# Hand-synchronised two-layer GNN block (graph convolution, then masked eight-head attention), software-pipelined over 32 batches

A Trainium2 kernel in raw Bass, reviewed for correctness before it was run.

## The reference

~~~python
import numpy as np
import jax
import jax.numpy as jnp
def _softmax(x, axis=-1):
    return jax.nn.softmax(x, axis=axis)
def _gelu(x):
    return jax.nn.gelu(x, approximate=True)
def _silu(x):
    return jax.nn.silu(x)
def _sigmoid(x):
    return jax.nn.sigmoid(x)
def _layernorm(x, axis=-1, eps=1e-05):
    m = jnp.mean(x, axis=axis, keepdims=True)
    v = jnp.var(x, axis=axis, keepdims=True)
    return (x - m) / jnp.sqrt(v + eps)
def _scatter_add(tgt, idx, src, axis=0):
    return tgt.at[idx].add(src)
def _segment_sum(src, seg, n):
    return jax.ops.segment_sum(src, seg, n)
kernel_name = 'mk_adj_preln_d2_adj_r2_ae43e3'
def setup_inputs(seed: int=0):
    np.random.seed(seed)
    _w = jnp.asarray
    def _rec_inputs():
        import jax
        import jax.numpy as jnp
        _gk = jax.random.key(seed)
        x = -0.0003929 + 0.9999 * jax.random.normal(jax.random.fold_in(_gk, 1), (32, 256, 256), jnp.float32)
        _a = jax.random.bernoulli(jax.random.fold_in(_gk, 2), 0.0625, (256, 256))
        _a = jnp.logical_or(_a, jnp.swapaxes(_a, -1, -2))
        _a = jnp.logical_or(_a, jnp.eye(256, dtype=bool))
        _af = _a.astype(jnp.float32)
        _af = _af * jax.random.uniform(jax.random.fold_in(_gk, 3), (256, 256), jnp.float32, 0.05, 1)
        adj = _af
        return (x, adj)
    x, adj = _rec_inputs()
    def _L0_gnn_setup():
        import jax, jax.numpy as jnp
        import numpy as np
        B, N, D, O = (8, 2048, 256, 256)
        key = jax.random.key(seed)
        k1, k2, k3, k4 = jax.random.split(key, 4)
        x = jax.random.normal(k1, (B, N, D), dtype=jnp.float32)
        adj = jax.random.uniform(k2, (N, N), dtype=jnp.float32)
        weight = jax.random.normal(k3, (D, O), dtype=jnp.float32) * 0.02
        bias = jax.random.normal(k4, (O,), dtype=jnp.float32) * 0.02
        return {'x': x, 'adj': adj, 'weight': weight, 'bias': bias}
    _L0_gnn_all = _L0_gnn_setup()
    _L0_gnn_in = {k: v for k, v in _L0_gnn_all.items() if k in ('weight', 'bias')}
    del _L0_gnn_all
    def _L1_gnn_setup():
        import jax, jax.numpy as jnp
        import numpy as np
        B, N, D, H = (4, 1024, 256, 8)
        HD = D // H
        key = jax.random.key(seed)
        ks = jax.random.split(key, 10)
        x = jax.random.normal(ks[0], (B, N, D), dtype=jnp.float32)
        adj = (jax.random.uniform(ks[1], (N, N)) < 0.1).astype(jnp.float32)
        s = 1.0 / np.sqrt(D)
        Wq = jax.random.normal(ks[2], (D, D), dtype=jnp.float32) * s
        Wk = jax.random.normal(ks[3], (D, D), dtype=jnp.float32) * s
        Wv = jax.random.normal(ks[4], (D, D), dtype=jnp.float32) * s
        Wo = jax.random.normal(ks[5], (D, D), dtype=jnp.float32) * s
        bq = jnp.zeros((D,), jnp.float32)
        bk = jnp.zeros((D,), jnp.float32)
        bv = jnp.zeros((D,), jnp.float32)
        bo = jnp.zeros((D,), jnp.float32)
        return {'x': x, 'adj': adj, 'Wq': Wq, 'bq': bq, 'Wk': Wk, 'bk': bk, 'Wv': Wv, 'bv': bv, 'Wo': Wo, 'bo': bo}
    _L1_gnn_all = _L1_gnn_setup()
    _L1_gnn_in = {k: v for k, v in _L1_gnn_all.items() if k in ('Wq', 'bq', 'Wk', 'bk', 'Wv', 'bv', 'Wo', 'bo')}
    del _L1_gnn_all
    return {'x': x, 'adj': adj, 'L0_gnn_weight': _L0_gnn_in['weight'], 'L0_gnn_bias': _L0_gnn_in['bias'], 'L1_gnn_Wq': _L1_gnn_in['Wq'], 'L1_gnn_bq': _L1_gnn_in['bq'], 'L1_gnn_Wk': _L1_gnn_in['Wk'], 'L1_gnn_bk': _L1_gnn_in['bk'], 'L1_gnn_Wv': _L1_gnn_in['Wv'], 'L1_gnn_bv': _L1_gnn_in['bv'], 'L1_gnn_Wo': _L1_gnn_in['Wo'], 'L1_gnn_bo': _L1_gnn_in['bo']}
def reference(x, adj, L0_gnn_weight, L0_gnn_bias, L1_gnn_Wq, L1_gnn_bq, L1_gnn_Wk, L1_gnn_bk, L1_gnn_Wv, L1_gnn_bv, L1_gnn_Wo, L1_gnn_bo):
    import jax
    import jax.numpy as jnp
    def _L0_gnn_ref(x, adj, weight, bias):
        import jax, jax.numpy as jnp
        import numpy as np
        B, N, D, O = (8, 2048, 256, 256)
        y = jnp.einsum('nm,bmd->bnd', adj, x)
        out = jnp.einsum('bnd,do->bno', y, weight) + bias
        return out
    def _L1_gnn_ref(x, adj, Wq, bq, Wk, bk, Wv, bv, Wo, bo):
        import jax, jax.numpy as jnp
        import numpy as np
        B, N, D, H = (4, 1024, 256, 8)
        HD = D // H
        b, n, d = x.shape
        q = (x @ Wq + bq).reshape(b, n, H, HD)
        k = (x @ Wk + bk).reshape(b, n, H, HD)
        v = (x @ Wv + bv).reshape(b, n, H, HD)
        scores = jnp.einsum('bqhd,bkhd->bhqk', q, k) / jnp.sqrt(jnp.float32(HD))
        scores = scores + (1.0 - adj)[None, None, :, :] * -1000000000.0
        attn = jax.nn.softmax(scores, axis=-1)
        out = jnp.einsum('bhqk,bkhd->bqhd', attn, v).reshape(b, n, d)
        return out @ Wo + bo
    h = jnp.maximum(_layernorm(x, axis=-1), 0.0)
    x = x + _L0_gnn_ref(h, adj, L0_gnn_weight, L0_gnn_bias)
    h = jnp.maximum(_layernorm(x, axis=-1), 0.0)
    x = x + _L1_gnn_ref(h, adj, L1_gnn_Wq, L1_gnn_bq, L1_gnn_Wk, L1_gnn_bk, L1_gnn_Wv, L1_gnn_bv, L1_gnn_Wo, L1_gnn_bo)
    return x
_drawn_inputs = setup_inputs
def setup_inputs(seed=0):
    import zlib
    import numpy as np
    out = dict(_drawn_inputs(seed))
    spreads = {'L1_gnn_bq': (0.0, 0.1),
     'L1_gnn_bk': (0.0, 0.1),
     'L1_gnn_bv': (0.0, 0.1),
     'L1_gnn_bo': (0.0, 0.1)}
    factors = {'L0_gnn_bias': 7.125}
    for name, (base, spread) in spreads.items():
        noise = np.random.default_rng([zlib.crc32(name.encode()), seed]).standard_normal(out[name].shape)
        drawn = base * np.exp(spread * noise) if base else spread * noise
        out[name] = jnp.asarray(drawn.astype(out[name].dtype))
    for name, factor in factors.items():
        out[name] = (out[name] * factor).astype(out[name].dtype)
    return out
~~~

## The kernel

A first version; none has passed the check yet.

The kernel fuses both pre-norm layers for all 32 batches and keeps the adjacency, mask and weights resident in SBUF. Each engine runs its own stream of steps. At step b, batch b is in softmax and transposes, b+1 in its Q/K/V projections, b+2 in the graph convolution, and b-1 in its output projection and store. Scores use a high/low float32r split of q and k, stacked to a contraction of 128, so that one fast matmul gives nearly fp32 products. Counting semaphores order everything, with targets computed from the batch number; four unrolled steps precede the loop and five follow it.

~~~python
import math
from contextlib import ExitStack
import concourse.bass as bass
from concourse import mybir
class Batch:
    def __init__(self, i, u):
        self.i, self.u = i, u
    def plus(self, d):
        return Batch(self.i + (self.u + d) // 2, (self.u + d) % 2)
    @property
    def par(self):
        return self.u
    def index(self):
        return 2 * self.i + self.u
    def count(self, per, k):
        return self.i * (2 * per) + (self.u * per + k)
    def turn(self, per, k):
        return self.i * per + k
def wait(eng, sem, value):
    if isinstance(value, int) and value <= 0:
        return
    eng.wait_ge(sem, value)
def gnn_attention_kernel(nc, x, adj, w0, b0, wq, bq, wk, bk, wv, bv, wo, bo, out):
    f32, f32r = mybir.dt.float32, mybir.dt.float32r
    ALU = mybir.AluOpType
    ACT = mybir.ActivationFunctionType
    B, N, D = x.shape
    P = 128
    C = N // P
    K = D // P
    H = 8
    HD = D // H
    G = 2
    HG = H // G
    J = HG
    S_BANKS = 3
    LAST = B - 1
    SCALE = -1.0 / math.sqrt(HD)
    FAR = 1.0e9
    EPS = 1e-5
    BIG = 3.0e38
    with ExitStack() as ctx:
        def sb(name, shape, dt=f32):
            return ctx.enter_context(nc.sbuf_tensor(name, shape, dt))
        def sem(name):
            return ctx.enter_context(nc.semaphore(name))
        ident = sb("ident", [P, P])
        neghalf = sb("neghalf", [P, C])
        minus_one = sb("minus_one", [P, C])
        eps = sb("eps", [P, C])
        adj_nat = sb("adj_nat", [P, C, N])
        adj_t = sb("adj_t", [P, C, N])
        far = sb("far", [P, C, N])
        w0_sb = sb("w0_sb", [P, K, D])
        wq_sb = sb("wq_sb", [P, K, D])
        wk_sb = sb("wk_sb", [P, K, D])
        wv_sb = sb("wv_sb", [P, K, D])
        wo_sb = sb("wo_sb", [P, K, D])
        wqs = sb("wqs", [P, K, G, J * HD])
        wks = sb("wks", [P, K, G, J * HD])
        b0_bc = sb("b0_bc", [P, D])
        c_bc = sb("c_bc", [P, D])
        bo_bc = sb("bo_bc", [P, D])
        bv_col = sb("bv_col", [P, K])
        bq_col = sb("bq_col", [P, G])
        bqs = sb("bqs", [P, G])
        bk_col = sb("bk_col", [P, G])
        xt = sb("xt", [P, 2, C, D])
        xb = sb("xb", [P, 2, C, D])
        st0 = sb("st0", [P, C, 6])
        mv0 = sb("mv0", [P, C, 2])
        ve0 = sb("ve0", [P, 2, C])
        rs0 = sb("rs0", [P, C])
        nb0 = sb("nb0", [P, C])
        st1 = sb("st1", [P, C, 6])
        mv1 = sb("mv1", [P, C, 2])
        ve1 = sb("ve1", [P, 2, C])
        rs1 = sb("rs1", [P, C])
        nb1 = sb("nb1", [P, C])
        h0 = sb("h0", [P, C, D])
        yt = sb("yt", [P, K, N])
        x1 = sb("x1", [P, C, D])
        x1c = sb("x1c", [P, 2, C, D])
        h1 = sb("h1", [P, C, D])
        h1t = sb("h1t", [P, K, N])
        qk_src = sb("qk_src", [P, 2, 2, 2, G * N], f32r)
        qk_st = sb("qk_st", [P, 2, 2, J, G * N], f32r)
        v_sb = sb("v_sb", [P, 2, C, D])
        probs = sb("probs", [P, 4, C, N])
        nmax = sb("nmax", [P, 2, H, C])
        zsum = sb("zsum", [P, 2, H, C])
        zinv = sb("zinv", [P, 2, C, H, HD])
        probs_t = sb("probs_t", [P, H, C, N])
        zt = sb("zt", [P, G, N])
        attn_t = sb("attn_t", [P, G, N])
        x2 = sb("x2", [P, 2, C, D])
        s_ps = [ctx.enter_context(nc.psum_tensor(f"s_ps{n}", [P, C, N], f32)) for n in range(S_BANKS)]
        pt_ps = [ctx.enter_context(nc.psum_tensor(f"pt_ps{n}", [P, C, N], f32)) for n in range(2)]
        o_ps = ctx.enter_context(nc.psum_tensor("o_ps", [P, G, N], f32))
        d_ps = [ctx.enter_context(nc.psum_tensor(f"d_ps{n}", [P, 2, N], f32)) for n in range(2)]
        const_in = sem("const_in")
        ident_zero, ident_ready = sem("ident_zero"), sem("ident_ready")
        adjt_mm, adjt_ready = sem("adjt_mm"), sem("adjt_ready")
        far_step, far_ready = sem("far_step"), sem("far_ready")
        wqk_ready, c_mm, c_ready = sem("wqk_ready"), sem("c_mm"), sem("c_ready")
        x_in = [sem("x_in0"), sem("x_in1")]
        st0_done, mv0_done, ve0_done, rs0_done, nb0_done = map(
            sem, ("st0_done", "mv0_done", "ve0_done", "rs0_done", "nb0_done"))
        xb_ready, h0_ready, yt_mm, yt_ready, out0_mm, x1_ready = map(
            sem, ("xb_ready", "h0_ready", "yt_mm", "yt_ready", "out0_mm", "x1_ready"))
        st1_done, mv1_done, ve1_done, rs1_done, nb1_done = map(
            sem, ("st1_done", "mv1_done", "ve1_done", "rs1_done", "nb1_done"))
        h1_ready, x1c_ready, h1t_mm, h1t_ready = map(sem, ("h1_ready", "x1c_ready", "h1t_mm", "h1t_ready"))
        q_mm, qhi_ready, qlo_ready = map(sem, ("q_mm", "qhi_ready", "qlo_ready"))
        k_mm, khi_ready, klo_ready = map(sem, ("k_mm", "khi_ready", "klo_ready"))
        v_mm, v_ready = sem("v_mm"), sem("v_ready")
        stacked = [[sem(f"stacked{p}_{j}") for j in range(J)] for p in range(2)]
        qk_mm, min_ready, exp_ready, pt_mm = map(sem, ("qk_mm", "min_ready", "exp_ready", "pt_mm"))
        pt_out = [sem("pt_out0"), sem("pt_out1")]
        pv_mm, zinv_ready, zt_mm, zt_ready = map(sem, ("pv_mm", "zinv_ready", "zt_mm", "zt_ready"))
        attn_ready, out1_mm, x2_ready = map(sem, ("attn_ready", "out1_mm", "x2_ready"))
        stored = [sem("stored0"), sem("stored1")]
        rows = lambda ap: ap.rearrange("(p c) d -> p c d", c=C)
        feat = lambda ap: ap.rearrange("(k p) n -> p k n", p=P)
        NCONST = 9 + 2 * J
        def steps(eng, step):
            for n in (-2, -1, 0, 1):
                step(Batch(n // 2, n % 2), n)
            with eng.Fori(1, B // 2 - 2) as i:
                for u in range(2):
                    step(Batch(i, u), None)
            for n in range(B - 4, B + 1):
                step(Batch(n // 2, n % 2), n)
        def has(n, d):
            return n is None or 0 <= n + d <= LAST
        def ahead(b, h):
            return (b, h, 0) if h < H else (b.plus(1), h - H, 1)
        block = ctx.enter_context(nc.Block())
        @block.sync
        def _(sp):
            def load(dst, src, short=False):
                sp.dma_start(dst, src, allow_slow_non_contiguous=short).then_inc(const_in, 16)
            def load_x(b):
                sp.dma_start(xt[:, b.par, :, :], rows(x[b.index(), :, :])).then_inc(x_in[b.par], 16)
            load(adj_nat[:, :, :], rows(adj))
            load_x(Batch(0, 0))
            load(w0_sb[:, :, :], feat(w0))
            load(b0_bc[:, :], b0.partition_broadcast(P))
            load(wq_sb[:, :, :], feat(wq))
            load(wk_sb[:, :, :], feat(wk))
            load(wv_sb[:, :, :], feat(wv))
            load(wo_sb[:, :, :], feat(wo))
            load(bo_bc[:, :], bo.partition_broadcast(P))
            load(bv_col[:, :], bv.rearrange("(k p) -> p k", p=P), short=True)
            for j in range(J):
                for col, src in ((bq_col, bq), (bk_col, bk)):
                    load(col[HD * j:HD * (j + 1), :],
                         src[2 * HD * j:2 * HD * (j + 1)].rearrange("(g d) -> d g", g=G), short=True)
            def step(b, n):
                if has(n, 3):
                    nxt = b.plus(3)
                    wait(sp, h0_ready, nxt.count(1, -1))
                    wait(sp, xb_ready, nxt.count(1, -1))
                    load_x(nxt)
                if has(n, -1):
                    prev = b.plus(-1)
                    wait(sp, x2_ready, prev.count(1, 1))
                    sp.dma_start(rows(out[prev.index(), :, :]), x2[:, prev.par, :, :]).then_inc(
                        stored[prev.par], 16)
                if has(n, 1):
                    nxt = b.plus(1)
                    p = nxt.par
                    wait(sp, qlo_ready, nxt.count(1, 1))
                    wait(sp, klo_ready, nxt.count(1, 1))
                    for j in range(J):
                        wait(sp, qk_mm, nxt.count(H, 2 * j + 2 - 2 * H))
                        for r in range(4):
                            src = qk_src[HD * j:HD * (j + 1), p, :, :, :].rearrange("p t s n -> p (t s) n")
                            first, second = r % 2, 2 + r // 2
                            sp.dma_start(
                                qk_st[HD * r:HD * (r + 1), p, :, j, :].bitcast(f32),
                                src[:, first:second + 1:second - first, :].bitcast(f32),
                            ).then_inc(stacked[p][j], 16)
            steps(sp, step)
            sp.wait_ge(stored[0], 16 * (B // 2))
            sp.wait_ge(stored[1], 16 * (B // 2))
        @block.gpsimd
        def _(pool):
            nc.gpsimd.memset(neghalf[:, :], -0.5)
            nc.gpsimd.memset(minus_one[:, :], -1.0)
            nc.gpsimd.memset(eps[:, :], EPS)
            nc.gpsimd.memset(ident[:, :], 0.0).then_inc(ident_zero, 1)
            pool.wait_ge(ident_zero, 1)
            nc.gpsimd.affine_select(out=ident[:, :], in_=ident[:, :], compare_op=ALU.not_equal, fill=1.0,
                                    base=0, pattern=[[-1, P]], channel_multiplier=1).then_inc(ident_ready, 1)
            pool.wait_ge(ident_ready, 1)
            pool.wait_ge(const_in, 16 * NCONST)
            pool.wait_ge(c_ready, 1)
            def norm_factors(b, mv, mv_done, ve, ve_done, rs, rs_done, nb, nb_done, used):
                wait(pool, mv_done, b.count(1, 1))
                nc.gpsimd.tensor_tensor(ve[:, 1, :], mv[:, :, 0], minus_one[:, :], ALU.mult)
                nc.gpsimd.tensor_tensor(ve[:, 0, :], mv[:, :, 1], eps[:, :], ALU.add).then_inc(ve_done, 1)
                wait(pool, used, b.count(1, 0))
                wait(pool, ve_done, b.count(1, 1))
                nc.gpsimd.tensor_tensor(rs[:, :], ve[:, 0, :], neghalf[:, :], ALU.pow).then_inc(rs_done, 1)
                wait(pool, rs_done, b.count(1, 1))
                nc.gpsimd.tensor_tensor(nb[:, :], ve[:, 1, :], rs[:, :], ALU.mult).then_inc(nb_done, 1)
            def step(b, n):
                if has(n, 1):
                    nxt = b.plus(1)
                    wait(pool, x1_ready, nxt.count(1, 1))
                    wait(pool, x2_ready, nxt.count(1, -1))
                    bc = c_bc[:, :].unsqueeze(1).broadcast_to([P, C, D])
                    nc.gpsimd.tensor_tensor(x1c[:, nxt.par, :, :], x1[:, :, :], bc,
                                            ALU.add).then_inc(x1c_ready, 1)
                if has(n, 2):
                    nxt = b.plus(2)
                    norm_factors(nxt, mv0, mv0_done, ve0, ve0_done, rs0, rs0_done, nb0, nb0_done, h0_ready)
                    wait(pool, x_in[nxt.par], nxt.turn(16, 16))
                    wait(pool, x1_ready, nxt.count(1, -1))
                    bc = b0_bc[:, :].unsqueeze(1).broadcast_to([P, C, D])
                    nc.gpsimd.tensor_tensor(xb[:, nxt.par, :, :], xt[:, nxt.par, :, :], bc,
                                            ALU.add).then_inc(xb_ready, 1)
                    norm_factors(nxt, mv1, mv1_done, ve1, ve1_done, rs1, rs1_done, nb1, nb1_done, h1_ready)
            steps(pool, step)
        @block.vector
        def _(dve):
            dve.wait_ge(const_in, 16 * NCONST)
            dve.wait_ge(adjt_mm, 1)
            nc.vector.tensor_copy(adj_t[:, :, :], pt_ps[0][:, :, :]).then_inc(adjt_ready, 1)
            by_chunk = adj_nat[:, :, :].rearrange("p c (k d) -> p c d k", d=C)
            for c in range(C):
                nc.vector.tensor_scalar(far[:, c, :].rearrange("p (d k) -> p d k", d=C), by_chunk[:, c, :, :],
                                        -1.0, 1.0, ALU.mult, ALU.add).then_inc(far_step, 1)
            dve.wait_ge(far_step, C)
            nc.vector.tensor_scalar(far[:, :, :], far[:, :, :], FAR, None, ALU.mult).then_inc(far_ready, 1)
            dve.wait_ge(far_ready, 1)
            for k in range(K):
                for dst, src, s in ((wqs, wq_sb, SCALE), (wks, wk_sb, 1.0)):
                    nc.vector.tensor_scalar(dst[:, k, :, :].rearrange("p g (j d) -> p g j d", j=J),
                                            src[:, k, :].rearrange("p (j g d) -> p g j d", j=J, g=G),
                                            s, None, ALU.mult)
            nc.vector.tensor_scalar(bqs[:, :], bq_col[:, :], SCALE, None, ALU.mult).then_inc(wqk_ready, 1)
            dve.wait_ge(wqk_ready, 1)
            dve.wait_ge(c_mm, 1)
            nc.vector.tensor_tensor(c_bc[:, :], pt_ps[1][:, 0, :], bo_bc[:, :], ALU.add).then_inc(c_ready, 1)
            def low_part(b, t, bank, col, hi_ready, lo_ready):
                wait(dve, hi_ready, b.count(1, 1))
                for g in range(G):
                    last = nc.vector.scalar_tensor_tensor(
                        out=qk_src[:, b.par, t, 1, N * g:N * (g + 1)], in0=bank[:, g, :],
                        scalar=col[:, g:g + 1], in1=qk_src[:, b.par, t, 0, N * g:N * (g + 1)].bitcast(f32),
                        op0=ALU.add, op1=ALU.subtract)
                last.then_inc(lo_ready, 1)
            def stats(b, src, st, st_done, mv, mv_done, used):
                for c in range(C):
                    last = nc.vector.bn_stats(st[:, c, :], src[:, c, :])
                last.then_inc(st_done, 1)
                wait(dve, st_done, b.count(1, 1))
                wait(dve, used, b.count(1, 0))
                dve.wait_ge(const_in, 16 * NCONST)
                for c in range(C):
                    last = nc.vector.bn_aggr(mv[:, c, :], st[:, c, :])
                last.then_inc(mv_done, 1)
            def step(b, n):
                for h in range(H):
                    bb, hh, d = ahead(b, h + 2)
                    if has(n, d):
                        wait(dve, qk_mm, bb.count(H, hh + 1))
                        dve.wait_ge(far_ready, 1)
                        bank = s_ps[hh % S_BANKS]
                        for c in range(C):
                            last = nc.vector.tensor_tensor_reduce(
                                bank[:, c, :], bank[:, c, :], far[:, c, :], 1.0, BIG, ALU.add, ALU.min,
                                nmax[:, bb.par, hh, c:c + 1])
                        last.then_inc(min_ready, 1)
                    if h == 0 and has(n, 2):
                        nxt = b.plus(2)
                        wait(dve, x_in[nxt.par], nxt.turn(16, 16))
                        stats(nxt, xt[:, nxt.par, :, :], st0, st0_done, mv0, mv0_done, nb0_done)
                    if h == 1 and has(n, -1):
                        prev = b.plus(-1)
                        wait(dve, zt_ready, prev.count(1, 1))
                        wait(dve, pv_mm, prev.count(G, G))
                        wait(dve, out1_mm, prev.count(1, 0))
                        nc.vector.tensor_tensor(attn_t[:, :, :], o_ps[:, :, :], zt[:, :, :],
                                                ALU.mult).then_inc(attn_ready, 1)
                    if h == 2 and has(n, -1):
                        prev = b.plus(-1)
                        wait(dve, out1_mm, prev.count(1, 1))
                        wait(dve, x1c_ready, prev.count(1, 1))
                        wait(dve, stored[prev.par], prev.turn(16, 0))
                        nc.vector.tensor_tensor(x2[:, prev.par, :, :], d_ps[1][:, :, :],
                                                x1c[:, prev.par, :, :], ALU.add).then_inc(x2_ready, 1)
                    if h == 3 and has(n, 1):
                        low_part(b.plus(1), 0, d_ps[1], bqs, qhi_ready, qlo_ready)
                    if h == 4 and has(n, 1):
                        low_part(b.plus(1), 1, d_ps[0], bk_col, khi_ready, klo_ready)
                    if h % 2 == 1 and has(n, 0):
                        wait(dve, pt_mm, b.count(H, h + 1))
                        wait(dve, pv_mm, b.count(G, h // HG + 1 - G))
                        nc.vector.tensor_copy(probs_t[:, h, :, :], pt_ps[1][:, :, :]).then_inc(pt_out[1], 1)
                    if h == 7:
                        if has(n, 0):
                            wait(dve, exp_ready, b.count(H, H))
                            wait(dve, zt_mm, b.count(1, -1))
                            for c in range(C):
                                last = nc.vector.reciprocal(
                                    zinv[:, b.par, c, :, :],
                                    zsum[:, b.par, :, c].unsqueeze(2).broadcast_to([P, H, HD]))
                            last.then_inc(zinv_ready, 1)
                        if has(n, 2):
                            nxt = b.plus(2)
                            wait(dve, out0_mm, nxt.count(1, 1))
                            wait(dve, xb_ready, nxt.count(1, 1))
                            wait(dve, x1c_ready, nxt.count(1, 0))
                            wait(dve, h1_ready, nxt.count(1, 0))
                            nc.vector.tensor_tensor(x1[:, :, :], d_ps[1][:, :, :], xb[:, nxt.par, :, :],
                                                    ALU.add).then_inc(x1_ready, 1)
                            wait(dve, x1_ready, nxt.count(1, 1))
                            stats(nxt, x1, st1, st1_done, mv1, mv1_done, nb1_done)
            steps(dve, step)
        @block.scalar
        def _(act):
            act.wait_ge(const_in, 16 * NCONST)
            act.wait_ge(wqk_ready, 1)
            def normed(b, dst, src, rs, nb, nb_done, used, ready):
                wait(act, nb_done, b.count(1, 1))
                wait(act, used, b.count(1, 0))
                for c in range(C):
                    last = nc.scalar.activation(dst[:, c, :], src[:, c, :], ACT.Relu, bias=nb[:, c:c + 1],
                                                scale=rs[:, c:c + 1])
                last.then_inc(ready, 1)
            def high_part(b, t, bank, col, mm, ready):
                wait(act, mm, b.count(1, 1))
                for j in range(J):
                    wait(act, stacked[b.par][j], b.turn(64, 0))
                for g in range(G):
                    last = nc.scalar.activation(qk_src[:, b.par, t, 0, N * g:N * (g + 1)], bank[:, g, :],
                                                ACT.Identity, bias=col[:, g:g + 1])
                last.then_inc(ready, 1)
            def step(b, n):
                for h in range(H):
                    bb, hh, d = ahead(b, h + 1)
                    if has(n, d):
                        wait(act, min_ready, bb.count(H, hh + 1))
                        wait(act, pt_mm, bb.count(H, hh + 1 - 4))
                        if hh == 0:
                            wait(act, zinv_ready, bb.count(1, -1))
                        for c in range(C):
                            last = nc.scalar.activation(
                                probs[:, hh % 4, c, :], s_ps[hh % S_BANKS][:, c, :], ACT.Exp,
                                bias=nmax[:, bb.par, hh, c:c + 1], scale=-1.0,
                                accum_out=zsum[:, bb.par, hh, c:c + 1])
                        last.then_inc(exp_ready, 1)
                    if h % 2 == 0 and has(n, 0):
                        wait(act, pt_mm, b.count(H, h + 1))
                        wait(act, pv_mm, b.count(G, h // HG + 1 - G))
                        nc.scalar.activation(probs_t[:, h, :, :], pt_ps[0][:, :, :], ACT.Copy).then_inc(
                            pt_out[0], 1)
                    if h == 0 and has(n, -1):
                        prev = b.plus(-1)
                        wait(act, zt_mm, prev.count(1, 1))
                        wait(act, attn_ready, prev.count(1, 0))
                        nc.scalar.activation(zt[:, :, :], d_ps[0][:, :, :], ACT.Copy).then_inc(zt_ready, 1)
                    if h == 0 and has(n, 1):
                        normed(b.plus(1), h1, x1, rs1, nb1, nb1_done, h1t_mm, h1_ready)
                    if h == 1 and has(n, 1):
                        nxt = b.plus(1)
                        wait(act, h1t_mm, nxt.count(1, 1))
                        wait(act, v_mm, nxt.count(1, 0))
                        nc.scalar.activation(h1t[:, :, :], d_ps[0][:, :, :], ACT.Copy).then_inc(h1t_ready, 1)
                    if h == 2 and has(n, 1):
                        high_part(b.plus(1), 0, d_ps[1], bqs, q_mm, qhi_ready)
                    if h == 3 and has(n, 1):
                        high_part(b.plus(1), 1, d_ps[0], bk_col, k_mm, khi_ready)
                    if h == 3 and has(n, 2):
                        nxt = b.plus(2)
                        normed(nxt, h0, xt[:, nxt.par, :, :], rs0, nb0, nb0_done, yt_mm, h0_ready)
                    if h == 4 and has(n, 1):
                        nxt = b.plus(1)
                        wait(act, v_mm, nxt.count(1, 1))
                        wait(act, pv_mm, nxt.count(G, -G))
                        nc.scalar.activation(v_sb[:, nxt.par, :, :], d_ps[1][:, :, :], ACT.Copy).then_inc(
                            v_ready, 1)
                    if h == 5 and has(n, 2):
                        nxt = b.plus(2)
                        wait(act, yt_mm, nxt.count(1, 1))
                        wait(act, out0_mm, nxt.count(1, 0))
                        nc.scalar.activation(yt[:, :, :], d_ps[0][:, :, :], ACT.Copy).then_inc(yt_ready, 1)
            steps(act, step)
        @block.tensor
        def _(pe):
            def product(dst, left, right, terms):
                for t in range(terms):
                    last = nc.tensor.matmul(dst, left(t), right(t), start=(t == 0), stop=(t == terms - 1))
                return last
            pe.wait_ge(ident_ready, 1)
            pe.wait_ge(const_in, 16 * NCONST)
            for d in range(C):
                for c in range(C):
                    last = nc.tensor.transpose(pt_ps[0][:, d, P * c:P * (c + 1)], adj_nat[:, c, d::C],
                                               ident[:, :])
            last.then_inc(adjt_mm, 1)
            product(pt_ps[1][:, 0, :], lambda k: bv_col[:, k:k + 1].broadcast_to([P, P]),
                    lambda k: wo_sb[:, k, :], K).then_inc(c_mm, 1)
            pe.wait_ge(adjt_ready, 1)
            pe.wait_ge(c_ready, 1)
            pe.wait_ge(wqk_ready, 1)
            def weighted(b, g):
                wait(pe, v_ready, b.count(1, 1))
                for half in range(2):
                    wait(pe, pt_out[half], b.count(HG, 2 * (g + 1)))
                if g == 0:
                    wait(pe, attn_ready, b.count(1, 0))
                for c in range(C):
                    for j in range(HG):
                        h = HG * g + j
                        last = nc.tensor.matmul(o_ps[HD * j:HD * (j + 1), g, :],
                                                v_sb[:, b.par, c, HD * h:HD * (h + 1)],
                                                probs_t[:, h, c, :], start=(c == 0), stop=(c == C - 1))
                last.then_inc(pv_mm, 1)
            def step(b, n):
                for h in range(H):
                    bb, hh, d = ahead(b, h + 2)
                    if has(n, d):
                        if hh % 2 == 0:
                            wait(pe, stacked[bb.par][hh // 2], bb.turn(64, 64))
                        wait(pe, exp_ready, bb.count(H, hh - 2 if hh >= S_BANKS else (-1, 0, -2)[hh]))
                        for c in range(C):
                            last = nc.tensor.matmul(
                                s_ps[hh % S_BANKS][:, c, :],
                                qk_st[:, bb.par, 0, hh // 2, N * (hh % 2) + P * c:N * (hh % 2) + P * (c + 1)],
                                qk_st[:, bb.par, 1, hh // 2, N * (hh % 2):N * (hh % 2 + 1)],
                                start=True, stop=True)
                        last.then_inc(qk_mm, 1)
                    if has(n, 0):
                        wait(pe, exp_ready, b.count(H, h + 1))
                        wait(pe, pt_out[h % 2], b.count(HG, h // 2))
                        for d in range(C):
                            for c in range(C):
                                last = nc.tensor.transpose(pt_ps[h % 2][:, d, P * c:P * (c + 1)],
                                                           probs[:, h % 4, c, P * d:P * (d + 1)], ident[:, :])
                        last.then_inc(pt_mm, 1)
                    if h == 0 and has(n, -1):
                        prev = b.plus(-1)
                        wait(pe, zinv_ready, prev.count(1, 1))
                        wait(pe, yt_ready, prev.count(1, 3))
                        for g in range(G):
                            for c in range(C):
                                last = nc.tensor.transpose(
                                    d_ps[0][:, g, P * c:P * (c + 1)],
                                    zinv[:, prev.par, c, HG * g:HG * (g + 1), :].rearrange("p h d -> p (h d)"),
                                    ident[:, :])
                        last.then_inc(zt_mm, 1)
                        weighted(prev, 1)
                    if h == 1 and has(n, -1):
                        prev = b.plus(-1)
                        wait(pe, attn_ready, prev.count(1, 1))
                        wait(pe, x1_ready, prev.count(1, 3))
                        for c in range(C):
                            last = product(d_ps[1][:, c, :], lambda g: attn_t[:, g, P * c:P * (c + 1)],
                                           lambda g: wo_sb[:, g, :], G)
                        last.then_inc(out1_mm, 1)
                    if h == 1 and has(n, 1):
                        nxt = b.plus(1)
                        wait(pe, h1_ready, nxt.count(1, 1))
                        wait(pe, zt_ready, nxt.count(1, -1))
                        wait(pe, yt_ready, nxt.count(1, 1))
                        for k in range(K):
                            for c in range(C):
                                last = nc.tensor.transpose(d_ps[0][:, k, P * c:P * (c + 1)],
                                                           h1[:, c, P * k:P * (k + 1)], ident[:, :])
                        last.then_inc(h1t_mm, 1)
                    if h == 2 and has(n, 1):
                        nxt = b.plus(1)
                        wait(pe, h1t_ready, nxt.count(1, 1))
                        wait(pe, x2_ready, nxt.count(1, -1))
                        wait(pe, x1_ready, nxt.count(1, 1))
                        for g in range(G):
                            last = product(d_ps[1][:, g, :], lambda k: wqs[:, k, g, :],
                                           lambda k: h1t[:, k, :], K)
                        last.then_inc(q_mm, 1)
                    if h == 3 and has(n, 1):
                        nxt = b.plus(1)
                        for g in range(G):
                            last = product(d_ps[0][:, g, :], lambda k: wks[:, k, g, :],
                                           lambda k: h1t[:, k, :], K)
                        last.then_inc(k_mm, 1)
                    if h == 4 and has(n, 1):
                        nxt = b.plus(1)
                        wait(pe, qlo_ready, nxt.count(1, 1))
                        for c in range(C):
                            last = product(d_ps[1][:, c, :], lambda k: h1t[:, k, P * c:P * (c + 1)],
                                           lambda k: wv_sb[:, k, :], K)
                        last.then_inc(v_mm, 1)
                    if h == 4 and has(n, 0):
                        weighted(b, 0)
                    if h == 5 and has(n, 2):
                        nxt = b.plus(2)
                        wait(pe, h0_ready, nxt.count(1, 1))
                        wait(pe, klo_ready, nxt.count(1, 0))
                        for k in range(K):
                            last = product(d_ps[0][:, k, :], lambda c: h0[:, c, P * k:P * (k + 1)],
                                           lambda c: adj_t[:, c, :], C)
                        last.then_inc(yt_mm, 1)
                    if h == 6 and has(n, 2):
                        nxt = b.plus(2)
                        wait(pe, yt_ready, nxt.count(1, 1))
                        wait(pe, v_ready, nxt.count(1, 0))
                        for c in range(C):
                            last = product(d_ps[1][:, c, :], lambda k: yt[:, k, P * c:P * (c + 1)],
                                           lambda k: w0_sb[:, k, :], K)
                        last.then_inc(out0_mm, 1)
            steps(pe, step)
_INS = ['x', 'adj', 'L0_gnn_weight', 'L0_gnn_bias', 'L1_gnn_Wq', 'L1_gnn_bq', 'L1_gnn_Wk', 'L1_gnn_bk',
        'L1_gnn_Wv', 'L1_gnn_bv', 'L1_gnn_Wo', 'L1_gnn_bo']
def kernel(**inputs):
    import numpy as _np
    import concourse.bacc as _bacc
    from concourse import mybir as _mybir
    from concourse.bass_utils import run_bass_kernel_spmd as _run
    nc = _bacc.Bacc("TRN2", target_bir_lowering=False, num_devices=1)
    arrays, args = {}, []
    for name in _INS:
        a = _np.ascontiguousarray(inputs[name])
        arrays[f"in_{name}_dram"] = a
        args.append(nc.dram_tensor(f"in_{name}_dram", a.shape, _mybir.dt.from_np(a.dtype), kind="ExternalInput").ap())
    args.append(nc.dram_tensor("out_0_dram", inputs["x"].shape, _mybir.dt.float32, kind="ExternalOutput").ap())
    gnn_attention_kernel(nc, *args)
    r = _run(nc, [arrays], core_ids=[0])
    return r.results[0]["out_0_dram"]
~~~

## The check

The check is the build for the chip, then a run in the instruction-level simulator with its race detector on. The run must end, and the outputs must be finite and agree with the reference within bounds. The ways it can end:

A. it passes
B. a data race: two accesses to the same memory (SBUF, PSUM or DRAM) that nothing orders, a PSUM bank conflict among them
C. a semaphore race: a wait that different increments can meet, or an increment or clear that is not ordered with a wait and can change what the wait sees
D. deadlock or hang: instructions wait on each other for ever, whether the build finds the cycle, the simulator stops, or the run times out
E. NaN or inf turns up in an output or on the way
F. wrong values: finite, but they differ from the reference by more than the check allows
G. a read of memory that was never written or still holds another tile's data, or an access out of bounds
H. the build refuses the kernel: no space, an operand or instruction that the hardware rules do not allow, or a check of the builder such as low-precision accumulation
I. the chip stops the program with an error

## The review, before the run

**Step schedule.** `steps` runs n = -2..1 unrolled, then the loop over batches 2..27 (`Fori(1, B // 2 - 2)`, upper bound taken as exclusive), then n = 28..32. For batch m, `count(1, k)` is m + k. Work for batch n+d is guarded by `has(n, d)`, so each batch is produced once. `wait` drops targets at or below zero but puts no upper limit on them.

**Waits against increments at the tail (least trusted).** `d_ps[0]` carries, in turn: zt(b-1), h1t(b+1), k(b+1), yt(b+2). Before zt overwrites it, PE executes `wait(pe, yt_ready, prev.count(1, 3))`. With prev = b-1 the target is b+2, meaning yt of batch b+1 has been evacuated. In the loop that is the right predecessor.

`yt_ready` is incremented only in ACT's `if h == 5 and has(n, 2)`. That is n = -2..1 (4), the loop (26) and n = 28, 29 (2), 32 in total.
- n = 30: prev = 29, target 32, met.
- n = 31: prev = 30, target 33, never met.
- n = 32: target 34, never met.

`has(31, -1)` is true, so the wait at n = 31 is emitted. PE stops at h == 0, after the transposes of head 0 of batch 31. DVE then waits for `qk_mm` of (31, 3), ACT for `zt_mm` of batch 30, and SP for `x2_ready` of 31. No engine can supply the missing increment.

The twin wait `wait(pe, x1_ready, prev.count(1, 3))` has the same fault: `x1_ready` also ends at 32. The true predecessors at n = 31 are klo(31) for `d_ps[0]` and v(31) for `d_ps[1]`.

**Steady-state deadlock.** Walking one step h = 0..7 across PE, DVE, ACT, Pool and SP finds no cycle. Each wait is met earlier in the same step or before it.

**Score banks.** Eight heads rotate over three banks. The offsets `(-1, 0, -2)[hh]` name heads 6, 7 and 5 of the previous batch, and `hh - 2` names head hh-3. All are correct.

**Other PSUM.**
- `pt_ps` is held by `pt_out[h % 2]` at 4b + h//2.
- `o_ps` is held by `attn_ready`.
- `d_ps[1]` runs out1, x2, q, qlo, v, out0, x1, each with a wait.
- The four accumulating column groups in `weighted` lie in different quadrants. The Trainium skill's "PSUM — Partial Sum Buffer" makes `first_mm` clearing per bank and quadrant, so they are independent.
- All eight banks are used, and no more.

**SBUF reuse.**
- `xt` waits for `h0_ready` and `xb_ready` of m-2.
- `qk_src` waits for all four `stacked` counts at 64 per turn.
- `qk_st` waits for `qk_mm` of m-2.
- `probs` waits for `pt_mm` four heads back; `probs_t` waits for `pv_mm`.
- `zsum`, `zinv`, `x1c` and `x2` have correct two-batch distances.
- `st0`, `ve0` and `mv0` are ordered through `nb0_done`.

**DMA semaphores.** There are 9 + 8 = 17 constant loads, matching `NCONST`. Every wait takes a full total, and parity semaphores keep successive transfers apart.

**Layouts.** Node 2p+c is used consistently in `adj_t`, `far`, h1t and the output rows. The Q/K order (j g d) gives head 2j+g, matching `hh // 2` and `hh % 2`. `attn_t` rows match `wo_sb`.

**Numerics.** Scores are negated, `far` is added, the minimum is taken, and `scale=-1.0` restores the sign; exp arguments are at most zero. Since softmax rows sum to one, folding bv through Wo is exact up to rounding. No uninitialised read was found.

**Build.** SBUF use is about 134 KiB per partition. Remaining doubts are the float32r operands arriving through f32-bitcast DMAs and the output tile at partition 96. The Trainium skill's "DMA: Bandwidth & Descriptors" says a float32r destination counts as a cast, which explains the bitcasts.

Chances: A 2%, B 4%, C 2%, D 83%, E 1%, F 1%, G 1%, H 5%, I 1%.

Forecast: D.

## The result

The version deadlocked.

~~~text
DeadlockException: Deadlock detected!
simulate(): machine quiescent with 13 timeline(s) still parked — deadlock:
  core 0 I-1254: parked on SemWait { wait: SyncWait { sync_type: semaphore, id: 148, ant_name: Some("qk_mm"), wait_mode: sem_ge_imm, wait_value: Some(252), wait_reg: None }, receive_overhead_ns: 11 }
  core 0 I-1961: parked on SemWait { wait: SyncWait { sync_type: semaphore, id: 156, ant_name: Some("zt_mm"), wait_mode: sem_ge_imm, wait_value: Some(31), wait_reg: None }, receive_overhead_ns: 4 }
  core 0 I-3154: parked on DeviceAcquire { device: Engine { engine: PE, component: WAIT_STAGE }, role: OTHER, parts: DeviceParts { mask: 65535, mode: 0 } }
  core 0 I-3154: parked on SemWait { wait: SyncWait { sync_type: semaphore, id: 120, ant_name: Some("yt_ready"), wait_mode: sem_ge_imm, wait_value: Some(33), wait_reg: None }, receive_overhead_ns: 29 }
  core 0 I-3155: parked on DeviceAcquire { device: Engine { engine: PE, component: WAIT_STAGE }, role: OTHER, parts: DeviceParts { mask: 65535, mode: 0 } }
  core 0 I-3156: parked on DeviceAcquire { device: Engine { engine: PE, component: WAIT_STAGE }, role: OTHER, parts: DeviceParts { mask: 65535, mode: 0 } }
  core 0 I-3157: parked on DeviceAcquire { device: Engine { engine: PE, component: WAIT_STAGE }, role: OTHER, parts: DeviceParts { mask: 65535, mode: 0 } }
  core 0 I-3160: parked on DeviceAcquire { device: Engine { engine: PE, component: WAIT_STAGE }, role: OTHER, parts: DeviceParts { mask: 65535, mode: 0 } }
  core 0 I-3283: parked on SemWait { wait: SyncWait { sync_type: semaphore, id: 96, ant_name: Some("barrier_Pool_Activation_PE_DVE_SP_gather"), wait_mode: sem_ge_imm, wait_value: Some(4), wait_reg: None }, receive_overhead_ns: 8 }
  core 0 I-337: parked on SemWait { wait: SyncWait { sync_type: semaphore, id: 160, ant_name: Some("x2_ready"), wait_mode: sem_ge_imm, wait_value: Some(31), wait_reg: None }, receive_overhead_ns: 0 }
  The program has branches, so an instruction said to be still to come may never run.
  Core 0: PE is stuck at I-3154 (Matmult, kernel.py:451): yt_ready (Sem120) is 32 and must be >= 33. Everything found on this core that adds to it has run; ACT I-1868 (Activation, kernel.py:390) is the last in program order.
  Core 0: ACT is stuck at I-1961 (EventSemaphore, just before kernel.py:365): zt_mm (Sem156) is 30 and must be >= 31. PE I-3157 (Matmult, kernel.py:451) would add 1, but comes 3 instructions after I-3154, where PE is stuck; 1 more instruction would add to it.
[cut]
~~~

## The repair

A later version passed the same check. Against the failing version:

~~~diff
--- before.py
+++ after.py
@@ -98,6 +98,7 @@
         pt_ps = [ctx.enter_context(nc.psum_tensor(f"pt_ps{n}", [P, C, N], f32)) for n in range(2)]
         o_ps = ctx.enter_context(nc.psum_tensor("o_ps", [P, G, N], f32))
         d_ps = [ctx.enter_context(nc.psum_tensor(f"d_ps{n}", [P, 2, N], f32)) for n in range(2)]
+        wait_carrier = sem("wait_carrier")
         const_in = sem("const_in")
         ident_zero, ident_ready = sem("ident_zero"), sem("ident_ready")
         adjt_mm, adjt_ready = sem("adjt_mm"), sem("adjt_ready")
@@ -258,7 +259,7 @@
                 last.then_inc(st_done, 1)
                 wait(dve, st_done, b.count(1, 1))
                 wait(dve, used, b.count(1, 0))
-                dve.wait_ge(const_in, 16 * NCONST)
+                dve.sem_inc(wait_carrier)
                 for c in range(C):
                     last = nc.vector.bn_aggr(mv[:, c, :], st[:, c, :])
                 last.then_inc(mv_done, 1)
@@ -267,7 +268,7 @@
                     bb, hh, d = ahead(b, h + 2)
                     if has(n, d):
                         wait(dve, qk_mm, bb.count(H, hh + 1))
-                        dve.wait_ge(far_ready, 1)
+                        dve.sem_inc(wait_carrier)
                         bank = s_ps[hh % S_BANKS]
                         for c in range(C):
                             last = nc.vector.tensor_tensor_reduce(
@@ -445,7 +446,11 @@
                     if h == 0 and has(n, -1):
                         prev = b.plus(-1)
                         wait(pe, zinv_ready, prev.count(1, 1))
-                        wait(pe, yt_ready, prev.count(1, 3))
+                        if has(n, 1):
+                            wait(pe, yt_ready, prev.count(1, 3))
+                        else:
+                            wait(pe, klo_ready, B)
+                            wait(pe, zt_ready, prev.count(1, 0))
                         for g in range(G):
                             for c in range(C):
                                 last = nc.tensor.transpose(
@@ -457,7 +462,11 @@
                     if h == 1 and has(n, -1):
                         prev = b.plus(-1)
                         wait(pe, attn_ready, prev.count(1, 1))
-                        wait(pe, x1_ready, prev.count(1, 3))
+                        if has(n, 1):
+                            wait(pe, x1_ready, prev.count(1, 3))
+                        else:
+                            wait(pe, v_ready, B)
+                            wait(pe, x2_ready, prev.count(1, 0))
                         for c in range(C):
                             last = product(d_ps[1][:, c, :], lambda g: attn_t[:, g, P * c:P * (c + 1)],
                                            lambda g: wo_sb[:, g, :], G)
~~~

## Which parts matter

Each of these was run through the same check:

- the repair without its part at lines 261 to 261 (from `dve.wait_ge(const_in, 16 * NCONST)`) of the failing version: passed the check
- the repair without its part at lines 270 to 270 (from `dve.wait_ge(far_ready, 1)`) of the failing version: passed the check
- only the part of the repair at lines 101 to 101 (from `const_in = sem("const_in")`) of the failing version: deadlocked, as before
- only the part of the repair at lines 448 to 448 (from `wait(pe, yt_ready, prev.count(1, 3))`) of the failing version: deadlocked, as before
- only the part of the repair at lines 460 to 460 (from `wait(pe, x1_ready, prev.count(1, 3))`) of the failing version: deadlocked, as before
- the repair without its part at lines 448 to 448 (from `wait(pe, yt_ready, prev.count(1, 3))`) of the failing version: deadlocked, as before

## Why

The fault that stopped this run is one wait on PE, under `if h == 0 and has(n, -1)`: `wait(pe, yt_ready, prev.count(1, 3))`. For batch m, `count(1, k)` is m + k. With prev = n-1, the target at step n is therefore n+2.

The only increment of `yt_ready` is on ACT, under `if h == 5 and has(n, 2)`. The guard holds for n = -2..1 (4 increments), the loop over batches 2..27 (26), and n = 28 and 29 (2). That makes 32, which is the value the tool reports. Through n = 30 the target is at most 32 and is met. At n = 31, prev is 30 and the target is 33; at n = 32 it would be 34. The guard `has(n, -1)` still admits both steps. The wait asks for yt of batch b+1, and no batch 32 exists.

In code order, ACT's last increment belongs to step 29 and PE's wait to step 31. Nothing that could raise the count is still to come. This is an unreachable target and not a cycle: "yt_ready (Sem120) is 32 and must be >= 33. Everything found on this core that adds to it has run".

The other parked engines follow from PE standing still:
- ACT waits for `zt_mm` >= 31. That is `prev.count(1, 1)` with prev = 30, and the transposes that add it come after PE's wait.
- DVE's target of 252 on `qk_mm` is 31·8 + 4, head 3 of batch 31. PE would issue that head's scores at h = 1 of step 31, after the stuck point.
- SP's target of 31 on `x2_ready` is the x2 of batch 30, which DVE would write only after PE's output projection at h = 1.

The twin `wait(pe, x1_ready, prev.count(1, 3))` has the same arithmetic. `x1_ready` is raised under `has(n, 2)` and also ends at 32, so it too would stick at 33 in step 31 once the first wait were cured.

Two parts of the repair matter: the ones at `yt_ready` and at `x1_ready`. Each keeps the old wait while `has(n, 1)` holds, which is through n = 30. For the last two steps it names events that do happen. The yt part alone deadlocked, the x1 part alone deadlocked, and the whole repair without the yt part deadlocked. The message after the yt part alone is not shown; by the arithmetic it would be `x1_ready` at 32 against 33.

This is a cure, since the new waits name the real previous users of the banks. At n = 31 the last user of `d_ps[0]` is k of batch 31, read out by `klo_ready` = B. At n = 32 it is zt of batch 30, and `zt_ready` with `prev.count(1, 0)` gives 31. For `d_ps[1]` the users are v of batch 31 (`v_ready` = B) and then out1 of batch 30, read into x2 (`x2_ready` 31).

The `wait_carrier` parts have nothing to do with the deadlock. The repair passed with either of the two replacements undone (the old wait kept), and the semaphore's declaration alone deadlocked as before. The two waits they replace, on `const_in` and `far_ready`, were already met in DVE's preamble.

The evidence leaves some things open. The yt and x1 parts together without any `wait_carrier` change were not run. The repair without the x1 part was not run. Dropping the two waits for the last steps, instead of replacing them, was not run. The purpose of `wait_carrier` is not shown.

## On a chip

Yes: no instruction left in the program can raise `yt_ready` past 32, so PE would wait for ever on a chip and the execute would end in a timeout. This rests on the code's arithmetic and on the Trainium skill's "Debugging Trainium Hangs", which lists unsatisfiable semaphore waits as a cause of kernel hangs; no run on a chip is shown.

## The review in hindsight

The review was right, in the letter and in the line. The deciding step was to compare the guards of the two sides. `yt_ready` is raised under `has(n, 2)` and awaited under `has(n, -1)`, so it counted "32 in total" against "n = 31: prev = 30, target 33, never met." The tool printed the same two numbers. It also named the `x1_ready` twin, which fits the runs, since curing the yt wait alone still deadlocked. The places it gave for DVE (head 3 of batch 31) and ACT (`zt_mm` of batch 30) match the parked targets 252 and 31.

It has two small flaws. "SP for `x2_ready` of 31" does not say whether 31 is a target or a batch: the target is 31 and the batch is 30. "The true predecessors at n = 31 are klo(31) for `d_ps[0]` and v(31) for `d_ps[1]`" stops one step short. At n = 32 the previous users are zt(30) and out1(30), the latter read into x2(30), and the repair's waits name those too.

## What to carry to other kernels

In a software pipeline with unrolled head and tail, compare the guard of every wait with the guard of the increment it counts, and work out the target in each tail step against the semaphore's final total. A helper that drops targets at or below zero covers the head only; a look-ahead target such as `prev.count(1, 3)` can exceed the total at the end. When such a wait guards a reused bank, find the bank's real last user for each tail step and wait until its result has been read out. Look for a twin of the wait on the neighbouring bank, because here curing one of the two alone still deadlocked.
